# A change to a kernel

A Trainium2 kernel in raw Bass. Each change is traced through the code before it is run; then its result is given, and at the end why.

## The inputs

From the reference program:

~~~python
kernel_name = 'mk_gnn_resnorm_d4_gnn_r32_0ad430'
~~~

The reference program's inputs, by name, type and shape:

~~~text
x: float32 [3125, 128]
src: int32 [53125]
dst: int32 [53125]
edge_attr_20: float32 [53125, 20]
edge_attr_64: float32 [53125, 64]
edge_weight: float32 [53125]
L0_gnn_eps: float32 [4]
L0_gnn_W1: float32 [4, 32, 128]
L0_gnn_b1: float32 [4, 32]
L0_gnn_g1: float32 [4, 32]
L0_gnn_bt1: float32 [4, 32]
L0_gnn_W2: float32 [4, 32, 32]
L0_gnn_b2: float32 [4, 32]
L0_gnn_g2: float32 [4, 32]
L0_gnn_bt2: float32 [4, 32]
L0_gnn_W3: float32 [4, 128, 32]
L0_gnn_b3: float32 [4, 128]
L1_gnn_W1: float32 [128, 320]
L1_gnn_b1: float32 [128]
L1_gnn_W2: float32 [128, 128]
L1_gnn_b2: float32 [128]
L1_gnn_U1: float32 [128, 256]
L1_gnn_c1: float32 [128]
L1_gnn_U2: float32 [128, 128]
L1_gnn_c2: float32 [128]
L2_gnn_W1: float32 [3, 128, 256]
L2_gnn_W2: float32 [3, 256, 128]
L2_gnn_gamma: float32 [3, 256]
L2_gnn_beta: float32 [3, 256]
L2_gnn_t: float32 [3]
L3_gnn_W_in: float32 [128, 128]
L3_gnn_b_in: float32 [128]
L3_gnn_W_f: float32 [128, 20]
L3_gnn_b_f: float32 [128]
L3_gnn_W_out: float32 [128, 128]
L3_gnn_b_out: float32 [128]
~~~

## The kernel

This version passes the check below. Parts that the changes do not touch are left out, as marked.

~~~python
import numpy as np
import concourse.bass as bass
import concourse.mybir as mybir
from contextlib import ExitStack
F32, BF16, F16 = mybir.dt.float32, mybir.dt.bfloat16, mybir.dt.float16
I32, I16 = mybir.dt.int32, mybir.dt.int16
ALU = mybir.AluOpType
ACT = mybir.ActivationFunctionType
AX = mybir.AxisListType
N = 3125
E = 53125
D = 128
P = 125
NT = N // P
NC = E // P
CR = 85
CJ = NC // CR
UH = 3
US = 2 * UH
STEPS = (NC + US - 1) // US
WN = 20
NW = (N + WN - 1) // WN
F = 4
WG = 4
NG = (NW + WG - 1) // WG
WCOLS = NT * WN
WBASE = 512
NKEY = NW + NT
SC = 4
KEPT = 9500
PW = 450
PIECES = [(j, j * PW, min(PW, N - j * PW)) for j in range((N + PW - 1) // PW)]
# ... lines 33 to 35 left out
GL, GH = 4, 32
FE, FR = 64, 20
ROW = 24
ONE_C, RCUT_C, DST_C, SRC_C = 20, 21, 22, 23
AL, AH = 3, 256
EPS_MSG = 1e-7
EPS_BN = 1e-5
EPS_LN = 1e-5
# ... lines 44 to 49 stand in the diff
class Steps:
    def __init__(self, eng, sem, base=0, apart=False):
        self.eng, self.sem, self.base, self.n, self.apart = eng, sem, base, 0, apart
    def __call__(self, ins):
        self.n += 1
        ins.then_inc(self.sem, 1)
        self.eng.wait_ge(self.sem, self.base + self.n)
        if self.apart:
            self.eng.nop(nofuse=True)
class Words:
    def __init__(self, region, at=0, end=None):
        self.region, self.at, self.end = region, at, end or region.shape[1]
    def __call__(self, rows, cols, dt=F32):
        words = cols if dt in (F32, I32) else (cols + 1) // 2
        ap = self.region[:, self.at:self.at + words]
        self.at += words
        assert self.at <= self.end, (self.at, self.end)
        return (ap if dt == F32 else ap.bitcast(dt))[0:rows, 0:cols]
def build(nc, a, out):
    ctx = ExitStack()
    with ctx, nc.allow_non_contiguous_dma(reason="small columns"):
        used, held = {}, []
        def sem(name):
            used[name] = used.get(name, 0) + 1
            held.append(nc.alloc_semaphore(f"{name}_{used[name]}"))
            return held[-1]
# ... lines 76 to 80 left out
        adj_all = ctx.enter_context(nc.sbuf_tensor("adj", [P, NT * N + WN - 5], F16))
        adj = adj_all[:, 0:NT * N].rearrange("p (s n) -> p s n", n=N)
        work = ctx.enter_context(nc.sbuf_tensor("work", [128, 4 * N], F32))
        small = ctx.enter_context(nc.sbuf_tensor("small", [128, 1256], F32))
        ranges = ctx.enter_context(nc.sbuf_tensor("ranges", [1, RW], I32))
        ident = ctx.enter_context(nc.sbuf_tensor("ident", [128, 128], F32))
        pay = ctx.enter_context(nc.sbuf_tensor("pay", [P, 2 * SC * ROW], F32))
        ps = ctx.enter_context(nc.psum_tensor("ps", [128, 8, 512], F32))
        T = [work[:, k * N:(k + 1) * N] for k in range(4)]
        p_rows = nc.dram_tensor("p_rows", (N, D), F32, kind="Internal").ap()
        h_rows = nc.dram_tensor("h_rows", (N, D), F32, kind="Internal").ap()
        edge_rows = nc.dram_tensor("edge_rows", (E, ROW), F32, kind="Internal").ap()
        deg_row = nc.dram_tensor("deg_row", (1, N), F32, kind="Internal").ap()
        places = nc.dram_tensor("places", (P, NC), I32, kind="Internal").ap()
        over_d = nc.dram_tensor("over_d", (NC,), I32, kind="Internal").ap()
        x_kept = nc.dram_tensor("x_kept", (D, N), F32, kind="Internal").ap()
        G = dict(nc=nc, a=a, out=out, sem=sem, adj=adj, adj_all=adj_all, over_d=over_d, adj_words=adj_all[:, :].bitcast(F32), work=work, small=small,
                 ranges=ranges, ident=ident, ps=ps, T=T, p_rows=p_rows, h_rows=h_rows, edge_rows=edge_rows,
                 deg_row=deg_row, x_kept=x_kept, pay=pay, places=places)
# ... lines 100 to 113 left out
def load_range(nc, eng, ranges, row, w, steps, size):
    word = eng.value_load(ranges[0:1, bass.ds(w + NT * row, 1)], min_val=0, max_val=(NC << 8) + steps)
    return nc.s_assert_within(word >> 8, 0, NC), nc.s_assert_within(word & 255, 1, steps)
class Passed:
    def __init__(self, nc, eng, steps):
        self.nc, self.eng, self.top = nc, eng, NT * steps
        self.register = eng.alloc_register(f"steps_{nc.get_next_instruction_name()}")
        eng.reg_mov(self.register, 0)
    def now(self):
        return self.nc.s_assert_within(self.eng.snap(self.register, min_val=1, max_val=self.top), 1, self.top)
    def add(self, steps):
        self.eng.reg_add(self.register, self.register, steps)
def first_of_all(q):
    return isinstance(q, int) and q == 0
MAGIC = 12582912.0
def prepare(G, keep):
    nc, a, sem, work, ranges, ident, ps = (G[k] for k in ("nc", "a", "sem", "work", "ranges", "ident", "ps"))
# ... lines 131 to 133 left out
    ROWS = CJ * P
    o_ = Words(work, 0, KEPT)
    dst_i, src_i = o_(CR, ROWS, I32), o_(CR, ROWS, I32)
# ... lines 137 to 140 left out
    place, earlier, chosen, hot = ([o_(P, n, dt) for _ in range(2)] for n, dt in (
# ... lines 142 to 152 left out
    table, tmp, first, steps_n = w_(1, RW), w_(1, NT), w_(1, NT), w_(1, NT)
    NB = NT + NT % 2
    bin_id, bins = w_(P, NB), w_(1, NB + 1)
    before, rest = w_(P, P, BF16), w_(P, P, BF16)
    ident16 = ident[:, :].bitcast(BF16).rearrange("p (c t) -> p c t", t=2)[0:CR, 0:CR, 1]
    s_rows, s_load, s_const, s_v = sem("rows_loaded"), sem("sources_loaded"), sem("constants_ready"), sem("vector_step")
    s_keys, s_keym, s_hot, s_rank = sem("keys_ready"), sem("keys_reduced"), sem("bin_hot"), sem("bin_ranked")
    s_chosen, s_placed, s_bin, s_scan = sem("chosen"), sem("placed"), sem("bin_end_kept"), sem("bin_scanned")
    s_p, s_early = sem("pool_step"), sem("earlier_edges_read_out")
    s_parts, s_pick, s_moved = sem("row_parts_ready"), sem("picks_ready"), sem("chunks_moved")
    s_out, s_over, s_listed = sem("lows_read_out"), sem("list_ready"), sem("list_written")
    MOVES = [(4 + h, h) for h in range(2)]
    HALF = F * NW // 2
    with nc.Block() as block:
        @block.sync
        def _(eng):
            eng.dma_start(dst_i, a["dst"].rearrange("(r c) -> r c", r=CR)).then_inc(s_rows, 16)
            eng.dma_start(src_i, a["src"].rearrange("(r c) -> r c", r=CR)).then_inc(s_rows, 16)
            eng.dma_start(raw_s, a["src_cols"][:, :]).then_inc(s_load, 16)
            eng.wait_ge(s_over, 1)
            eng.dma_start(over_d.rearrange("(r j) -> r j", r=CR), over_i).then_inc(s_listed, 16)
            eng.wait_ge(s_listed, 16)
# ... lines 175 to 335 left out
            def hots(k, h):
                eng.tensor_scalar(hot[k], hi, bin_id[:, bass.ds(h, 1)], None, ALU.is_equal).then_inc(s_hot, 1)
# ... lines 338 to 370 left out
    nc, sem, work, ps, adj_all, adj, places, over_d = (
        G[k] for k in ("nc", "sem", "work", "ps", "adj_all", "adj", "places", "over_d"))
    key_v, low_v, key_c, low_c, over_n, over, place_i = (keep[k] for k in (
        "key_v", "low_v", "key_c", "low_c", "over_n", "over", "place_i"))
# ... lines 375 to 380 left out
    s_const, s_code, s_used, s_kept = sem("constants_ready"), sem("hots_ready"), sem("hots_used"), sem("window_kept")
    s_over, s_x, s_sum, s_added = sem("list_loaded"), sem("listed_hot"), sem("listed_summed"), sem("listed_added")
    s_place = sem("places_saved")
# ... lines 384 to 394 left out
        def _(eng):
            eng.dma_start(over, over_d.rearrange("(o c) -> o c", o=1)).then_inc(s_over, 16)
            eng.dma_start(places[:, :], place_i).then_inc(s_place, 16)
            eng.wait_ge(s_place, 16)
        @block.gpsimd
        def _(eng):
            imprecise = dict(allow_small_or_imprecise_dtypes=True)
            eng.iota(code, pattern=[[1, WCOLS]], base=0, channel_multiplier=0, **imprecise).then_inc(s_const, 1)
            eng.iota(base_w, pattern=[[WBASE, NW]], base=0, channel_multiplier=0, **imprecise).then_inc(s_const, 1)
            eng.memset(adj_all[:, NT * N:NT * N + WN - 5], 0.0).then_inc(s_const, 1)
            eng.iota(low_iota, pattern=[[1, P]], base=0, channel_multiplier=0, **imprecise).then_inc(s_const, 1)
# ... lines 406 to 467 left out
def gin(G):
    nc, a, sem, small, ident, ps, adj, T = (G[k] for k in ("nc", "a", "sem", "small", "ident", "ps", "adj", "T"))
    s_ = Words(small)
# ... lines 471 to 473 left out
    w1l, w1e, w2l, w3l = s_(D, GH), s_(D, GH), s_(GH, GH), s_(GH, D)
# ... lines 475 to 481 left out
    rest = y_(P, NT * GH).rearrange("p (s c) -> p s c", c=GH)
    X, S, zb, h = T[1], T[2], T[3][0:GH, :], T[2][0:GH, :]
    halves = [(0, 0, 16), (1, 16, NT)]
    s_load, s_merge, s_v = sem("weights_loaded"), sem("merge_ready"), sem("vector_step")
    s_wl, s_xa, s_xv = sem("layer_weights_ready"), sem("x_by_scalar"), sem("x_by_vector")
    s_y, s_hi, s_parts = sem("y_ready"), sem("y_high_ready"), sem("y_parts_ready")
# ... lines 488 to 492 left out
    with nc.Block() as block:
        @block.sync
        def _(eng):
            for dst, src in ((T[0], a["x"]), (w1, a["gin_w1"]), (w2, a["gin_w2"]), (w3, a["gin_w3"]),
                             (b3, a["gin_b3"]),
                             (eps, a["gin_eps"].rearrange("(o l) -> o l", o=1).to_broadcast([D, GL]))):
                eng.dma_start(dst, src).then_inc(s_load, 16)
            for i, name in enumerate(("b1", "g1", "bt1", "b2", "g2", "bt2")):
                eng.dma_start(vec[:, i * GL:(i + 1) * GL], a["gin_" + name]).then_inc(s_load, 16)
# ... lines 502 to 587 left out
        def _(eng):
            eng.wait_ge(s_merge, 1)
            with eng.Fori(0, GL) as l:
# ... lines 591 to 613 left out
                for j, c0, cw in PIECES:
# ... lines 615 to 619 left out
                    eng.matmul(ps[0:GH, j, 0:cw], w1e, X[:, c0:c0 + cw], start=False, stop=True).then_inc(s_z[0], 1)
# ... lines 621 to 627 left out
def layernorm(G, save_degree=False):
    nc, sem, small, ident, ps, T, deg_row = (G[k] for k in ("nc", "sem", "small", "ident", "ps", "T", "deg_row"))
    s_ = Words(small)
    ones, epsc, inv = s_(D, D), s_(D, 1), s_(P, NT)
    groups = [(g, range(4 * g, min(NT, 4 * g + 4))) for g in range((NT + 3) // 4)]
    z, d, sq = T[1], T[2], T[3]
    s_const, s_z, s_mean, s_d, s_sq = (sem(n) for n in ("constants_ready", "residual_added", "mean_ready",
# ... lines 635 to 637 left out
    with nc.Block() as block:
        @block.sync
        def _(eng):
            if save_degree:
                eng.dma_start(deg_row[:, :], T[2][3 * GH:3 * GH + 1, :]).then_inc(s_deg, 16)
                eng.wait_ge(s_deg, 16)
        @block.vector
        def _(eng):
            eng.memset(epsc, EPS_LN)
            eng.memset(ones, 1.0 / D).then_inc(s_const, 1)
# ... lines 648 to 651 left out
            for j, c0, cw in PIECES:
                eng.wait_ge(s_mean, j + 1)
                eng.tensor_tensor(d[:, c0:c0 + cw], z[:, c0:c0 + cw], ps[:, j, 0:cw], ALU.subtract).then_inc(s_d, 1)
# ... lines 655 to 661 left out
        def _(eng):
            eng.wait_ge(s_const, 1)
# ... lines 664 to 672 left out
            for g, tiles in groups:
                for i, s in enumerate(tiles):
                    ins = eng.matmul(ps[:, g, i * P:(i + 1) * P], inv[:, s:s + 1].to_broadcast([P, D]),
                                     ident[0:P, 0:P], start=True, stop=True)
                ins.then_inc(s_spread, 1)
        @block.scalar
        def _(eng):
            for j, c0, cw in PIECES:
                eng.wait_ge(s_d, j + 1)
                eng.activation(sq[:, c0:c0 + cw], d[:, c0:c0 + cw], ACT.Square).then_inc(s_sq, 1)
# ... lines 683 to 942 stand in the diff
        @block.sync
        def _(eng):
            for dst, src in ((w2, a["mlp_w2"]), (u1a, a["mlp_u1a"]), (u1b, a["mlp_u1b"]), (u2, a["mlp_u2"]),
                             (b2, a["mlp_b2"].rearrange("(o c) -> o c", o=1)), (deg, deg_row),
                             (c1, a["mlp_c1"].rearrange("(c o) -> c o", o=1)),
                             (c2, a["mlp_c2"].rearrange("(c o) -> c o", o=1))):
                eng.dma_start(dst, src).then_inc(s_load, 16)
            eng.dma_start(x, x_kept[:, :]).then_inc(s_back, 16)
        @block.tensor
        def _(eng):
            eng.wait_ge(s_load, 128)
            for j, c0, cw in PIECES:
                eng.matmul(ps[:, j, 0:cw], w2, R[:, c0:c0 + cw], start=True, stop=False)
                eng.matmul(ps[:, j, 0:cw], b2, deg[:, c0:c0 + cw], start=False, stop=True).then_inc(s_m, 1)
# ... lines 957 to 961 left out
            for j, c0, cw in PIECES:
                eng.wait_ge(s_uo, j + 1)
                eng.matmul(ps[:, j, 0:cw], u2, R[:, c0:c0 + cw], start=True, stop=True).then_inc(s_o, 1)
        @block.vector
        def _(eng):
            for j, c0, cw in PIECES:
                eng.wait_ge(s_m, j + 1)
                eng.tensor_copy(agg[:, c0:c0 + cw], ps[:, j, 0:cw]).then_inc(s_mo, 1)
            for j, c0, cw in PIECES:
                eng.wait_ge(s_o, j + 1)
                eng.tensor_scalar(out[:, c0:c0 + cw], ps[:, j, 0:cw], c2, None, ALU.add)
        @block.scalar
        def _(eng):
            for j, c0, cw in PIECES:
                eng.wait_ge(s_u, j + 1)
                eng.activation(R[:, c0:c0 + cw], ps[:, j, 0:cw], ACT.Relu, bias=c1).then_inc(s_uo, 1)
def genconv(G):
    nc, a, sem, small, ranges, ident, ps, adj, T, x_kept = (
        G[k] for k in ("nc", "a", "sem", "small", "ranges", "ident", "ps", "adj", "T", "x_kept"))
    pay, places, edge_rows = G["pay"], G["places"], G["edge_rows"]
# ... lines 982 to 984 left out
    s_ = Words(small)
    parts = [s_(P, 3 * D, BF16) for _ in range(2)]
    e = [s_(D, P) for _ in range(2)]
    m, rest = s_(D, P), s_(P, D)
# ... lines 989 to 999 left out
    PAIRS = NC // (2 * SC)
    EACH = PAIRS // AL
    MISC = ps[0:P, 7, 0:D]
    s_saved, s_t, s_w1, s_w2 = sem("x_saved"), sem("t_loaded"), sem("w1_loaded"), sem("w2_loaded")
    s_v, s_spread, s_top, s_band = sem("vector_step"), sem("spread_ready"), sem("spread_reduced"), sem("bands_ready")
    s_z, s_e, s_m, s_f = sem("exponents_ready"), sem("exp_ready"), sem("message_ready"), sem("weighted_ready")
    s_tr, s_hi, s_rest, s_mid, s_parts = (sem(n) for n in ("transposed", "high_ready", "rest_ready", "middle_ready",
# ... lines 1007 to 1012 left out
    s_pay, s_sc = [sem(f"edges_loaded_{b}") for b in "ab"], [sem(f"edges_scattered_{b}") for b in "ab"]
# ... lines 1014 to 1018 left out
    def tiles(eng, body):
# ... lines 1020 to 1228 left out
                        def body(s, k, first, last):
                            high(q, s, k, first)
                            if not last and not (isinstance(s, int) and s >= 23):
                                exponential(q, s + 2, k, False)
# ... lines 1233 to 1271 left out
                        def transpose(s, k):
                            n = r * (2 * NT) + q * NT + s
                            eng.wait_ge(s_e, n + 1) if q == 0 else eng.wait_ge(s_f, r * NT + s + 2)
                            eng.wait_ge(s_parts, n + 1)
                            eng.transpose(MISC, e[k], ident[:, :]).then_inc(s_tr, 1)
# ... lines 1277 to 1324 left out
def interaction(G):
    nc, a, sem, work, small, ranges, ident, ps, T = (
        G[k] for k in ("nc", "a", "sem", "work", "small", "ranges", "ident", "ps", "T"))
    h_rows, edge_rows = G["h_rows"], G["edge_rows"]
    x, S = T[0], T[2]
    S_late = work[:, 2 * N - P:3 * N]
    HALVES = range(2)
# ... lines 1332 to 1334 left out
    dst_i = free(P, NC + 1, I32)
    groups = [(g, range(4 * g, min(NT, 4 * g + 4))) for g in range((NT + 3) // 4)]
    stage = [free(P, 4 * D) for _ in groups]
    gathered, pre, soft, msg, hot = ([free(P, UH * n) for _ in HALVES] for n in (D, D, D, D, P))
    attr_t = [free(UH * ROW, P) for _ in HALVES]
    attr, rel, rcut = free(P, US * ROW), free(P, US), free(P, US)
    iota, tile_lo, idx = free(P, P), free(P, NT), [free(P, UH, I32) for _ in HALVES]
    b_in, zero, w_f = free(P, D), free(1, D, BF16), free(UH * ROW, UH * D)
    s_ = Words(small)
# ... lines 1344 to 1346 left out
    s_load, s_const, s_er, s_dst = sem("weights_loaded"), sem("constants_ready"), sem("edge_rows_loaded"), sem("dst_ready")
    s_rows, s_h, s_hrow, s_wz = sem("rows_ready"), sem("h_read_out"), sem("h_rows_written"), sem("weights_zeroed")
    s_st, s_rel, s_hot, s_agg = sem("attributes_staged"), sem("places_ready"), sem("hots_ready"), sem("edges_summed")
    s_idx, s_g, s_tr, s_at, s_prod, s_pre, s_min, s_exp, s_ln, s_soft, s_msg = (
        [sem(f"{n}_{h}") for h in "ab"] for n in (
            "index_ready", "rows_gathered", "transposed", "attributes_ready", "filter_product", "filter_read_out",
            "bounded", "exp_ready", "log_ready", "softplus_ready", "message_ready"))
    s_half, s_tile, s_ev = sem("half_ready"), sem("tile_summed"), sem("tile_read_out")
    A_MAX = 40.0
    half = s_(D, 1)
    SUM, PROD, TRANS = ps[:, 7, 0:P], [ps[0:P, h, 0:UH * D] for h in HALVES], [ps[0:UH * ROW, 2 + h, 0:P] for h in HALVES]
    WEIGHTS = 16 * (2 + 2 * UH)
    s_in, s_one = sem("input_weights_loaded"), sem("rows_completed")
    def units(eng, body, first=None, second=None):
        def at(start, u):
            return nc.s_assert_within(start + u * US, 0, NC + 1 - US)
# ... lines 1363 to 1373 left out
        return eng.snap(register, min_val=1, max_val=NT * STEPS)
    with nc.Block() as block:
# ... lines 1376 to 1452 left out
            def hots(q):
                eng.wait_ge(s_agg, q + 1)
                for k in range(US):
                    ins = eng.tensor_scalar(hot[k // UH][:, k % UH * P:(k % UH + 1) * P], iota, rel[:, k:k + 1],
                                            rcut[:, k:k + 1], ALU.is_equal, ALU.mult)
                ins.then_inc(s_hot, 1)
# ... lines 1459 to 1489 left out
        def _(eng):
            eng.wait_ge(s_half, 1)
            def evacuate(w):
                eng.wait_ge(s_tile, w + 1)
                eng.activation(S_late[:, bass.ds(w * P, P)], SUM, ACT.Copy).then_inc(s_ev, 1)
# ... lines 1495 to 1510 left out
        def _(eng):
# ... lines 1512 to 1526 left out
            def closed():
                eng.matmul(SUM[:, 0:1], zero, zero[:, 0:1], start=False, stop=True,
                           skip_group_check=True).then_inc(s_tile, 1)
            def front(q):
                eng.wait_ge(s_st, q + 1)
                for h in HALVES:
                    eng.transpose(TRANS[h], attr[:, h * UH * ROW:(h + 1) * UH * ROW], ident[0:P, 0:P]).then_inc(s_tr[h], 1)
                for h in HALVES:
                    eng.wait_ge(s_at[h], q + 1)
                    eng.wait_ge(s_pre[h], q + 1)
                    eng.matmul(PROD[h], attr_t[h], w_f, start=True, stop=True).then_inc(s_prod[h], 1)
            def totals(q):
                eng.wait_ge(s_hot, q + 1)
# ... lines 1540 to 1545 left out
            def first(w, c, q):
# ... lines 1547 to 1549 left out
            def second(w, c, q):
                front(q)
                eng.wait_ge(s_ev, w + 1)
# ... lines 1553 to 1555 left out
            def body(w, c, q):
                front(q)
                totals(q)
# ... lines 1559 to 1567 left out
        def _(eng):
            for j, c0, cw in PIECES:
                eng.matmul(ps[:, j, 0:cw], w_out, S[:, c0:c0 + cw], start=True, stop=True).then_inc(s_o, 1)
        @block.scalar
        def _(eng):
            for j, c0, cw in PIECES:
                eng.wait_ge(s_m, j + 1)
                eng.activation(e[:, c0:c0 + cw], e[:, c0:c0 + cw], ACT.Exp).then_inc(s_e, 1)
            for j, c0, cw in PIECES:
                eng.wait_ge(s_e, j + 1)
                eng.activation(e[:, c0:c0 + cw], e[:, c0:c0 + cw], ACT.Ln, bias=half, scale=0.5).then_inc(s_l, 1)
# ... lines 1579 to 1589 left out
def store(G):
    nc, sem, T, out = G["nc"], G["sem"], G["T"], G["out"]
    s_out = sem("stored")
    with nc.Block() as block:
        @block.sync
        def _(eng):
            eng.dma_start(out[:, :], T[0]).then_inc(s_out, 16)
            eng.wait_ge(s_out, 16)
# ... lines 1598 to 1608 stand in the diff
             gin_w3=i["L0_gnn_W3"].transpose(2, 0, 1).reshape(GH, GL * D),
             gin_b3=i["L0_gnn_b3"].T, gin_eps=i["L0_gnn_eps"])
    for n in ("b1", "g1", "bt1", "b2", "g2", "bt2"):
        r["gin_" + n] = i["L0_gnn_" + n].T
    w1, u1 = i["L1_gnn_W1"].T, i["L1_gnn_U1"].T
    r.update(mlp_w1a=w1[:D], mlp_w1b=w1[D:2 * D], mlp_w1e=w1[2 * D:], mlp_b1=i["L1_gnn_b1"],
             mlp_w2=i["L1_gnn_W2"].T, mlp_b2=i["L1_gnn_b2"], mlp_u1a=u1[:D], mlp_u1b=u1[D:],
             mlp_c1=i["L1_gnn_c1"], mlp_u2=i["L1_gnn_U2"].T, mlp_c2=i["L1_gnn_c2"])
    gb = np.stack([i["L2_gnn_gamma"].reshape(AL, 2, D), i["L2_gnn_beta"].reshape(AL, 2, D)], axis=1)
    r.update(agg_w1=i["L2_gnn_W1"].transpose(1, 0, 2).reshape(D, AL * AH),
             agg_w2=i["L2_gnn_W2"].reshape(AL * 2, D, D).transpose(1, 0, 2),
             agg_vec=gb.transpose(3, 0, 1, 2).reshape(D, AL * 4), agg_t=i["L2_gnn_t"])
    r.update(int_w_in=i["L3_gnn_W_in"].T, int_b_in=i["L3_gnn_b_in"], int_w_f=i["L3_gnn_W_f"].T,
             int_b_f=i["L3_gnn_b_f"], int_w_out=i["L3_gnn_W_out"].T, int_b_out=i["L3_gnn_b_out"])
    return {k: np.ascontiguousarray(v) for k, v in r.items()}
# ... lines 1624 to 1634 left out
~~~

## The check

Each version is built for the chip and then run in the instruction-level simulator with its race detector on. The run must end, and the outputs must be finite and agree with the reference within bounds. A version can fail by a data race, a semaphore race, a deadlock, NaN or inf, wrong values, a read of memory that it has not written, or a refusal by the build. The simulator fills memory that was never written with NaN and refuses most reads of bytes that still belong to an earlier tile.

## Change 1, to the kernel above

~~~diff
--- before.py
+++ after.py
@@ -44,6 +44,14 @@
 BAND = 64.0
 REACH = 70.0
 LOG2 = float(np.log(2.0))
+EW, PAIR = 128, 2
+PAIRS = -(-E // (PAIR * EW))
+TP = PAIRS // 2
+MW = 64
+MT = -(-N // MW)
+VISITS = PAIRS + MT - 1
+KB, RING, LAG = 4, 4, 2
+assert PAIRS == 2 * TP and VISITS == 256 and N - (MT - 1) * MW < MW
 R_DST, R_SRC, R_BAND = range(3)
 RW = 2 * NT + 6
 assert STEPS < 256
@@ -683,260 +691,300 @@
             eng.wait_ge(s_const, 1)
             eng.wait_ge(s_var, 1)
             eng.activation(inv, ps[0:P, 7, 0:NT], ACT.Sqrt, bias=epsc[0:P, :]).then_inc(s_sd, 1)
-def walk(nc, eng, ranges, row, body, end):
-    def at(start, u):
-        return nc.s_assert_within(start + u * US, 0, NC + 1 - US)
-    passed = Passed(nc, eng, STEPS)
-    start, count = load_range(nc, eng, ranges, row, 0, STEPS, US)
-    body(0, at(start, 0), 0, True)
-    with eng.Fori(1, count) as u:
-        body(0, at(start, u), nc.s_assert_within(u, 1, STEPS), False)
-    passed.add(count)
-    with eng.Fori(1, NT) as w:
-        start, count = load_range(nc, eng, ranges, row, w, STEPS, US)
-        before = passed.now()
-        body(w, at(start, 0), before, True)
-        with eng.Fori(1, count) as u:
-            body(w, at(start, u), before + u, False)
-        passed.add(count)
-    end(passed.now())
 def edge_mlp(G):
-    nc, a, sem, work, small, ranges, ident, ps, T, p_rows, deg_row, x_kept = (
-        G[k] for k in ("nc", "a", "sem", "work", "small", "ranges", "ident", "ps", "T", "p_rows", "deg_row", "x_kept"))
-    x, R = T[0], T[2]
-    gathered = [T[0][0:P, h * UH * D:(h + 1) * UH * D] for h in range(2)]
-    HALVES = range(2)
-    q_rows = work[0:P, 4 * N - NT * D:4 * N].rearrange("p (s c) -> p s c", c=D)
-    r_ = Words(work, N, 2 * N)
-    src_i, dst_f = r_(P, NC + 1, I32), r_(P, NC + 1)
-    row_ring = r_(P, US * D)
-    rows = [row_ring[:, h * UH * D:(h + 1) * UH * D] for h in HALVES]
-    stage = [T[2][0:P, g * 512:(g + 1) * 512] for g in range(5)] + [row_ring[:, 0:512], row_ring[:, 512:640]]
-    hots = r_(P, US * P)
-    hot = [hots[:, h * UH * P:(h + 1) * UH * P] for h in HALVES]
-    dst_i = hots[:, 0:NC].bitcast(I32)
-    setup = Words(small)
-    wa, wb, b1 = setup(D, D), setup(D, D), setup(P, D)
-    hot16 = [r_(P, UH * P, BF16) for _ in HALVES]
-    q_part = [r_(P, D, BF16) for _ in range(3)]
-    tile_lo, iota = r_(P, NT), r_(P, P)
-    idx = [r_(P, UH, I32) for _ in HALVES]
+    nc, a, sem, work, small, ident, ps, T, p_rows, deg_row, x_kept, pay = (
+        G[k] for k in ("nc", "a", "sem", "work", "small", "ident", "ps", "T", "p_rows", "deg_row", "x_kept", "pay"))
+    x = T[0]
+    groups = [(g, range(4 * g, min(NT, 4 * g + 4))) for g in reversed(range((NT + 3) // 4))]
+    quads = [(g, range(4 * g, min(MT, 4 * g + 4))) for g in reversed(range((MT + 3) // 4))]
+    NGR, NQ = len(groups), len(quads)
+    l_ = Words(work)
+    gathered, dst_f = l_(EW, RING * PAIR * D), l_(EW, PAIR * PAIRS)
+    rows = [l_(EW, PAIR * D) for _ in range(2)]
+    kmat = [l_(128, PAIR * EW) for _ in range(KB)]
+    node_id, iota = l_(MW, MT), l_(EW, MW)
+    QW_AT, R_AT = 4 * N - MT * MW - MT * D, 4 * N - MT * MW
+    assert l_.at <= QW_AT
+    qw = work[:, QW_AT:R_AT]
+    qw3 = qw.rearrange("p (w c) -> p w c", c=D)
+    R = work[:, R_AT:4 * N]
+    stage = {g: work[0:P, R_AT + 512 * g:R_AT + 512 * g + len(t) * D] for g, t in groups[1:]}
+    stage[NGR - 1] = pay[0:P, 0:D]
+    HELD = 8
+    h_ = Words(work, QW_AT + 2 * D, QW_AT + HELD * D)
+    passed = h_(TP, 2 * VISITS, BF16)
     s_ = Words(small)
-    attr = [s_(FE, UH * P) for _ in HALVES]
-    zero = small[FE:FE + 1, UH * P:UH * P + D].bitcast(BF16)[:, 0:D]
-    w1e = s_(FE, D)
-    hot_t = [s_(P, UH * P, BF16) for _ in HALVES]
-    groups = [(g, range(4 * g, min(NT, 4 * g + 4))) for g in range((NT + 3) // 4)]
-    s_load, s_const, s_dst = sem("weights_loaded"), sem("constants_ready"), sem("dst_ready")
-    s_rows, s_p, s_q, s_prow = sem("rows_ready"), sem("p_read_out"), sem("q_read_out"), sem("p_rows_written")
-    s_idx, s_g, s_attr, s_h16, s_tr, s_ht, s_h32, s_prod, s_add, s_relu, s_tot = (
-        [sem(f"{n}_{h}") for h in "ab"] for n in (
-            "index_ready", "rows_gathered", "attributes", "hots_ready", "hots_transposed", "hots_t_ready",
-            "hots_widened", "products_ready", "preactivation", "relu_ready", "half_summed"))
-    s_kept, s_split, s_parts = sem("x_kept"), sem("split_step"), sem("q_parts_ready")
-    s_tile, s_ev = sem("tile_summed"), sem("tile_read_out")
-    SUM, PROD = ps[:, 7, 0:P], [ps[0:P, h, 0:UH * D] for h in HALVES]
-    TRANS = [ps[:, 2 + h, :].bitcast(BF16)[0:P, 0:UH * 128].rearrange("p (k e) -> p k e", e=128)[:, :, 0:P]
-             for h in HALVES]
-    ident16 = ident[:, :].bitcast(BF16).rearrange("p (c t) -> p c t", t=2)[0:P, 0:P, 1]
+    src_i = s_(EW, PAIR * PAIRS, I32)
+    hot_all = s_(EW, 2 * PAIR * MW)
+    hot = [hot_all[:, b * PAIR * MW:(b + 1) * PAIR * MW] for b in range(2)]
+    wa, b1 = hot_all[:, 0:D], hot_all[0:MW, 0:D]
+    wb = hot_all[:, D:2 * D]
+    iota_v = s_(TP, VISITS)
+    visit = iota_v[0:1, :].bitcast(I32)
+    done = s_(1, PAIRS, I32)
+    done_f = done.bitcast(F32)
+    tile_lo = s_(EW, MT)
+    last, group_id = s_(TP, 2, I32), s_(TP, 2)
+    last_f = last.bitcast(F32)
+    one16 = s_(TP, 1, BF16)
+    PROD = [ps[0:EW, b, 0:PAIR * D] for b in range(2)]
+    SUM = [ps[:, 4 + b, 0:MW] for b in range(2)]
+    PASSED = ps[0:1, 3, 0:VISITS]
+    s_last, s_w, s_b1, s_kept, s_src, s_dst = (sem(n) for n in (
+        "last_edges_loaded", "weights_loaded", "bias_loaded", "x_kept", "sources_loaded", "targets_loaded"))
+    s_const, s_place, s_qw, s_w1e, s_late = (sem(n) for n in (
+        "constants_ready", "places_ready", "tile_cleared", "w1e_loaded", "late_w1e_loaded"))
+    s_rows, s_p, s_prow, s_qrow, s_q = (sem(n) for n in (
+        "p_product", "p_read_out", "p_rows_written", "q_product", "q_read_out"))
+    s_t, s_pass, s_count, s_tab, s_f, s_clear = (sem(n) for n in (
+        "table_step", "passed_ready", "passed_counted", "visits_ready", "targets_ready", "sums_cleared"))
+    s_km = [sem(f"edges_loaded_{b}") for b in range(KB)]
+    s_g = [sem(f"rows_gathered_{b}") for b in range(RING)]
+    s_ht, s_prod, s_gd, s_add, s_relu, s_hot, s_tot, s_r = (sem(n) for n in (
+        "hots_by_node", "preactivation", "groups_gathered", "rows_added", "relu_ready", "hots_by_edge", "pair_summed",
+        "tile_added"))
+    def pair_of(v):
+        return nc.s_assert_within(v & 255, 0, PAIRS - 1)
+    def tile_of(v):
+        return nc.s_assert_within(v >> 8, 0, MT - 1)
+    def load_visit(eng, v):
+        at = v if isinstance(v, int) else nc.s_assert_within(v, 0, VISITS - 1)
+        return eng.value_load(visit[0:1, bass.ds(at, 1)], min_val=0, max_val=((MT - 1) << 8) + PAIRS - 1)
+    def quads_of(eng, body):
+        body(0, True, False)
+        with eng.Fori(1, VISITS // KB - 1) as i:
+            body(i * KB, False, False)
+        body(VISITS - KB, False, True)
     with nc.Block() as block:
         @block.sync
         def _(eng):
-            for dst, src in ((src_i[:, 0:NC], a["src_cols"]), (dst_i, a["dst_cols"]), (wa, a["mlp_w1a"]),
-                             (wb, a["mlp_w1b"]),
-                             (b1, a["mlp_b1"].rearrange("(o c) -> o c", o=1).to_broadcast([P, D]))):
-                eng.dma_start(dst, src).then_inc(s_load, 16)
-            eng.dma_start(x_kept[:, :], x).then_inc(s_kept, 16)
+            e3 = a["dst_all"][0:PAIR * EW * PAIRS].rearrange("(g e) -> g e", e=PAIR * EW)[:, PAIR * EW - 1:PAIR * EW]
+            eng.dma_start(last, e3.rearrange("(p j) e -> p (j e)", j=2)).then_inc(s_last, 16)
+            eng.dma_start(done, e3.rearrange("g e -> e g")).then_inc(s_last, 16)
+            eng.dma_start(wa, a["mlp_w1a"]).then_inc(s_w, 16)
+            eng.dma_start(wb, a["mlp_w1b"]).then_inc(s_w, 16)
+            eng.dma_start(src_i, a["src_all"]).then_inc(s_src, 16)
+            eng.wait_ge(s_rows, NGR)
+            eng.dma_start(b1, a["mlp_b1"].rearrange("(o c) -> o c", o=1).to_broadcast([MW, D])).then_inc(s_b1, 16)
             p_view = p_rows.rearrange("(s p) c -> p s c", p=P)
-            for g, tiles in groups:
-                eng.wait_ge(s_p, g + 1)
+            for n, (g, tiles) in enumerate(groups):
+                eng.wait_ge(s_p, n + 1)
                 eng.dma_start(p_view[:, tiles[0]:tiles[-1] + 1, :],
                               stage[g].rearrange("p (s c) -> p s c", c=D)).then_inc(s_prow, 16)
-            eng.wait_ge(s_rows, len(groups))
-            eng.wait_ge(s_q, len(groups))
-            eng.dma_start(w1e, a["mlp_w1e"]).then_inc(s_load, 16)
-            def body(w, c, q, opens):
-                for h in HALVES:
-                    if not first_of_all(q):
-                        eng.wait_ge(s_prod[h], q)
-                    eng.dma_start(attr[h], a["edge_attr_64"][:, bass.ds((c + h * UH) * P, UH * P)]).then_inc(s_attr[h], 16)
-            walk(nc, eng, ranges, R_DST, body, lambda q: None)
+            eng.wait_ge(s_qrow, NQ)
+            eng.wait_ge(s_kept, 16)
+            eng.dma_start(dst_f.bitcast(I32), a["dst_cols_all"]).then_inc(s_dst, 16)
+            eng.wait_ge(s_count, 1)
+            eng.dma_start(qw3[FE:128, 0:HELD, :],
+                          a["mlp_w1e"].unsqueeze(1).to_broadcast([FE, HELD, D])).then_inc(s_late, 16)
+            eng.wait_ge(s_tab, 1)
+            def body(v0, first, end):
+                for b in range(KB):
+                    v = v0 + b
+                    g = pair_of(load_visit(eng, v))
+                    eng.wait_ge(s_prod, v + 1)
+                    eng.dma_start(kmat[b][0:MW, :].bitcast(I32),
+                                  a["dst_all"].rearrange("(o e) -> o e", o=1)[:, bass.ds(g * (PAIR * EW), PAIR * EW)]
+                                  .to_broadcast([MW, PAIR * EW])).then_inc(s_km[b], 16)
+                    eng.dma_start(kmat[b][MW:128, :],
+                                  a["edge_attr_64"][:, bass.ds(g * (PAIR * EW), PAIR * EW)]).then_inc(s_km[b], 16)
+            quads_of(eng, body)
         @block.gpsimd
         def _(eng):
             imprecise = dict(allow_small_or_imprecise_dtypes=True)
-            eng.iota(tile_lo, pattern=[[P, NT]], base=0, channel_multiplier=0, **imprecise).then_inc(s_const, 1)
-            eng.iota(iota, pattern=[[1, P]], base=0, channel_multiplier=0, **imprecise).then_inc(s_const, 1)
-            eng.memset(src_i[:, NC:NC + 1], 0)
-            eng.memset(dst_f[:, NC:NC + 1], -1.0).then_inc(s_const, 1)
-            eng.wait_ge(s_load, 96)
-            eng.wait_ge(s_prow, 16 * len(groups))
+            eng.iota(group_id, pattern=[[1, 2]], base=0, channel_multiplier=2, **imprecise).then_inc(s_const, 1)
+            eng.iota(iota_v, pattern=[[1, VISITS]], base=0, channel_multiplier=0, **imprecise).then_inc(s_const, 1)
+            eng.memset(one16, 1.0).then_inc(s_const, 1)
+            eng.iota(tile_lo, pattern=[[MW, MT]], base=0, channel_multiplier=0, **imprecise).then_inc(s_const, 1)
+            eng.memset(qw3[0:MW, MT - 1, :], 0.0).then_inc(s_qw, 1)
+            eng.wait_ge(s_qrow, NQ)
             eng.wait_ge(s_kept, 16)
-            def body(w, c, q, opens):
-                for h in HALVES:
-                    if not first_of_all(q):
-                        eng.wait_ge(s_add[h], q)
+            eng.iota(node_id, pattern=[[MW, MT]], base=0, channel_multiplier=1, **imprecise).then_inc(s_place, 1)
+            eng.iota(iota, pattern=[[1, MW]], base=0, channel_multiplier=0, **imprecise).then_inc(s_place, 1)
+            eng.wait_ge(s_src, 16)
+            eng.wait_ge(s_tab, 1)
+            eng.wait_ge(s_prow, 16 * NGR)
+            for g in range(PAIRS + LAG):
+                if g < PAIRS:
+                    if g >= RING:
+                        n = eng.value_load(done[0:1, g - RING:g - RING + 1], min_val=1, max_val=VISITS)
+                        eng.wait_ge(s_add, nc.s_assert_within(n, 1, VISITS) + 2)
                         eng.nop(nofuse=True)
-                    eng.tensor_copy(idx[h], src_i[:, bass.ds(c + h * UH, UH)]).then_inc(s_idx[h], 1)
-                    eng.wait_ge(s_idx[h], q + 1)
+                    for k in range(PAIR):
+                        at = (g % RING * PAIR + k) * D
+                        c = g * PAIR + k
+                        eng.indirect_dma_start(gathered[:, at:at + D], None, p_rows[:, :],
+                                               bass.IndirectOffsetOnAxis(ap=src_i[:, c:c + 1], axis=0)
+                                               ).then_inc(s_g[g % RING], 16)
+                if g >= LAG:
+                    eng.wait_ge(s_g[(g - LAG) % RING], 16 * PAIR * ((g - LAG) // RING + 1))
+                    eng.nop(nofuse=True).then_inc(s_gd, 1)
+        @block.vector
+        def _(eng):
+            step = Steps(eng, s_t)
+            def tiles_of(out):
+                step(eng.tensor_scalar(out, out, 1.0 / MW, 0.5 / MW - 0.5, ALU.mult, ALU.add))
+                step(eng.tensor_scalar(out, out, MAGIC, -MAGIC, ALU.add, ALU.add))
+            eng.wait_ge(s_last, 32)
+            eng.wait_ge(s_const, 4)
+            step(eng.tensor_copy(last_f, last))
+            tiles_of(last_f)
+            step(eng.tensor_tensor(last_f, last_f, group_id, ALU.add))
+            for j in range(2):
+                ins = eng.tensor_scalar(passed[:, j * VISITS:(j + 1) * VISITS], iota_v, last_f[:, j:j + 1], None,
+                                        ALU.is_gt)
+            ins.then_inc(s_pass, 1)
+            step(eng.tensor_copy(done_f, done))
+            tiles_of(done_f)
+            step(eng.scalar_tensor_tensor(done_f, iota_v[0:1, 0:PAIRS], 1.0, done_f, ALU.add, ALU.add))
+            step(eng.tensor_copy(done, done_f))
+            eng.wait_ge(s_count, 1)
+            step(eng.tensor_scalar(iota_v[0:1, :], iota_v[0:1, :], 256.0, None, ALU.mult))
+            eng.scalar_tensor_tensor(visit, PASSED, -255.0, iota_v[0:1, :], ALU.mult, ALU.add).then_inc(s_tab, 1)
+            eng.wait_ge(s_b1, 16)
+            eng.wait_ge(s_qw, 1)
+            for n, (g, tiles) in enumerate(quads):
+                w0, n_w, tall = tiles[0], len(tiles), min(MW, N - tiles[0] * MW)
+                eng.wait_ge(s_qrow, n + 1)
+                eng.tensor_tensor(qw3[0:tall, w0:w0 + n_w, :],
+                                  ps[0:tall, 4 + g % 4, 0:n_w * D].rearrange("p (s c) -> p s c", c=D),
+                                  b1[0:tall, :].unsqueeze(1).to_broadcast([tall, n_w, D]), ALU.add).then_inc(s_q, 1)
+            eng.wait_ge(s_dst, 16)
+            eng.tensor_copy(dst_f, dst_f.bitcast(I32)).then_inc(s_f, 1)
+            eng.wait_ge(s_prow, 16 * NGR)
+            eng.memset(R, 0.0).then_inc(s_clear, 1)
+            for s in (s_add, s_r):
+                for _ in range(2):
+                    eng.nop(nofuse=True).then_inc(s, 1)
+            eng.wait_ge(s_place, 2)
+            eng.wait_ge(s_tab, 1)
+            eng.wait_ge(s_f, 1)
+            eng.wait_ge(s_q, NQ)
+            eng.wait_ge(s_clear, 1)
+            eng.nop(nofuse=True)
+            def hots(v, b, word, i):
+                g, w = pair_of(word), tile_of(word)
+                eng.wait_ge(s_km[b], i)
+                eng.nop(nofuse=True)
+                eng.tensor_scalar(kmat[b][0:MW, :], kmat[b][0:MW, :].bitcast(I32), node_id[:, bass.ds(w, 1)], None,
+                                  ALU.is_equal).then_inc(s_ht, 1)
+                eng.wait_ge(s_tot, v + 1)
+                eng.nop(nofuse=True)
+                for k in range(PAIR):
+                    ins = eng.tensor_scalar(hot[b % 2][:, k * MW:(k + 1) * MW], iota, tile_lo[:, bass.ds(w, 1)],
+                                            dst_f[:, bass.ds(g * PAIR + k, 1)], ALU.add, ALU.is_equal)
+                ins.then_inc(s_hot, 1)
+            def add(v, b, word):
+                g = pair_of(word)
+                eng.wait_ge(s_gd, g + 1)
+                eng.wait_ge(s_prod, v + KB + 1)
+                eng.wait_ge(s_tot, v + 1)
+                eng.nop(nofuse=True)
+                eng.tensor_tensor(rows[b % 2], PROD[b % 2],
+                                  gathered[:, bass.ds((g & (RING - 1)) * (PAIR * D), PAIR * D)],
+                                  ALU.add).then_inc(s_add, 1)
+            def collect(v, b, word):
+                w = tile_of(word)
+                eng.wait_ge(s_tot, v + 3)
+                eng.wait_ge(s_r, v + 2)
+                eng.nop(nofuse=True)
+                r = R[:, bass.ds(w * MW, MW)]
+                eng.tensor_tensor(r, r, SUM[b % 2], ALU.add).then_inc(s_r, 1)
+            def body(v0, first, end):
+                words = {0: load_visit(eng, v0)}
+                if first:
+                    hots(0, 0, words[0], 32)
+                else:
+                    words[-1] = load_visit(eng, v0 - 1)
+                for b in range(KB):
+                    v = v0 + b
+                    if b < KB - 1 or not end:
+                        words[b + 1] = load_visit(eng, v + 1)
+                        n = (v0 // KB if isinstance(v0, int) else v0 >> 2) + (b + 1) // KB
+                        hots(v + 1, (b + 1) % KB, words[b + 1], n * 32 + 32)
+                    add(v, b, words[b])
+                    if b or not first:
+                        collect(v - 1, (b - 1) % KB, words[b - 1])
+                if end:
+                    collect(VISITS - 1, KB - 1, words[KB - 1])
+            quads_of(eng, body)
+        @block.scalar
+        def _(eng):
+            eng.dma_start(x_kept[:, :], x).then_inc(s_kept, 16)
+            eng.dma_start(qw3[FE:128, HELD:MT, :],
+                          a["mlp_w1e"].unsqueeze(1).to_broadcast([FE, MT - HELD, D])).then_inc(s_w1e, 16)
+            for n, (g, tiles) in enumerate(groups):
+                eng.wait_ge(s_rows, n + 1)
+                eng.activation(stage[g], ps[0:P, g % 4, 0:len(tiles) * D], ACT.Copy).then_inc(s_p, 1)
+            def body(v0, first, end):
+                for b in range(KB):
+                    eng.wait_ge(s_add, v0 + (b + 3))
                     eng.nop(nofuse=True)
-                    for k in range(UH):
-                        eng.indirect_dma_start(gathered[h][:, k * D:(k + 1) * D], None, p_rows[:, :],
-                                               bass.IndirectOffsetOnAxis(ap=idx[h][:, k:k + 1], axis=0)
-                                               ).then_inc(s_g[h], 16)
-            walk(nc, eng, ranges, R_DST, body, lambda q: None)
-        @block.vector
-        def _(eng):
-            eng.wait_ge(s_load, 80)
-            eng.tensor_copy(dst_f[:, 0:NC], dst_i).then_inc(s_dst, 1)
-            for g, tiles in groups:
-                n = len(tiles)
-                eng.wait_ge(s_rows, g + 1)
-                eng.tensor_tensor(q_rows[:, tiles[0]:tiles[-1] + 1, :],
-                                  ps[0:P, 4 + g % 4, 0:n * D].rearrange("p (s c) -> p s c", c=D),
-                                  b1.unsqueeze(1).to_broadcast([P, n, D]), ALU.add).then_inc(s_q, 1)
-            eng.wait_ge(s_dst, 1)
-            eng.wait_ge(s_q, len(groups))
-            eng.memset(zero, 0.0).then_inc(s_const, 1)
-            eng.wait_ge(s_const, 4)
-            def hots_of(w, c, q, h):
-                if not first_of_all(q):
-                    eng.wait_ge(s_tr[h], q)
-                    eng.wait_ge(s_h32[h], q)
-                for k in range(UH):
-                    ins = eng.tensor_scalar(hot16[h][:, k * P:(k + 1) * P], iota, tile_lo[:, bass.ds(w, 1)],
-                                            dst_f[:, bass.ds(c + h * UH + k, 1)], ALU.add, ALU.is_equal)
-                ins.then_inc(s_h16[h], 1)
-            def add(n, h):
-                eng.wait_ge(s_prod[h], n)
-                eng.wait_ge(s_g[h], n * (16 * UH))
-                if h == 1 or not isinstance(n, int):
-                    eng.wait_ge(s_tot[h], n - 1 + h)
-                eng.tensor_tensor(rows[h], PROD[h], gathered[h], ALU.add).then_inc(s_add[h], 1)
-            def split(w, q):
-                rest = q_rows[:, bass.ds(w, 1), :].rearrange("p o c -> p (o c)")
-                if not first_of_all(q):
-                    for h in HALVES:
-                        eng.wait_ge(s_prod[h], q)
-                    eng.nop(nofuse=True)
-                for k in range(2):
-                    eng.tensor_copy(q_part[k], rest).then_inc(s_split, 1)
-                    eng.wait_ge(s_split, w * 4 + 2 * k + 1)
-                    eng.tensor_tensor(rest, rest, q_part[k], ALU.subtract).then_inc(s_split, 1)
-                    eng.wait_ge(s_split, w * 4 + 2 * k + 2)
-                    eng.nop(nofuse=True)
-                eng.tensor_copy(q_part[2], rest).then_inc(s_parts, 1)
-            def transposed(q, h):
-                eng.wait_ge(s_tr[h], q + 1)
-                if not first_of_all(q):
-                    eng.wait_ge(s_prod[h], q)
-                eng.tensor_copy(hot_t[h].rearrange("p (k e) -> p k e", e=P), TRANS[h]).then_inc(s_ht[h], 1)
-            def body(w, c, q, opens):
-                for h in HALVES:
-                    hots_of(w, c, q, h)
-                if not first_of_all(q):
-                    add(q, 1)
-                if opens:
-                    split(w, q)
-                for h in HALVES:
-                    transposed(q, h)
-                add(q + 1, 0)
-            walk(nc, eng, ranges, R_DST, body, lambda q: add(q, 1))
-        @block.scalar
-        def _(eng):
-            for g, tiles in groups:
-                eng.wait_ge(s_rows, g + 1)
-                eng.activation(stage[g], ps[0:P, g % 4, 0:len(tiles) * D], ACT.Copy).then_inc(s_p, 1)
-            eng.wait_ge(s_dst, 1)
-            def relu(n, h):
-                eng.wait_ge(s_add[h], n)
-                eng.activation(rows[h], rows[h], ACT.Relu).then_inc(s_relu[h], 1)
-            def widen(q, h):
-                eng.wait_ge(s_h16[h], q + 1)
-                if h == 1 or not first_of_all(q):
-                    eng.wait_ge(s_tot[h], q + h)
-                eng.activation(hot[h], hot16[h], ACT.Copy).then_inc(s_h32[h], 1)
-            def evacuate(w):
-                eng.wait_ge(s_tile, w)
-                at = nc.s_assert_within(w * P - P, 0, N - P) if not isinstance(w, int) else w * P - P
-                eng.activation(R[:, bass.ds(at, P)], SUM, ACT.Copy).then_inc(s_ev, 1)
-            def body(w, c, q, opens):
-                if not first_of_all(q):
-                    relu(q, 1)
-                widen(q, 0)
-                if opens and not first_of_all(q):
-                    evacuate(w)
-                widen(q, 1)
-                relu(q + 1, 0)
-            walk(nc, eng, ranges, R_DST, body, lambda q: relu(q, 1))
-            evacuate(NT)
+                    eng.activation(rows[b % 2], rows[b % 2], ACT.Relu).then_inc(s_relu, 1)
+            quads_of(eng, body)
         @block.tensor
         def _(eng):
-            eng.wait_ge(s_load, 80)
-            for g, tiles in groups:
-                if g >= 4:
-                    eng.wait_ge(s_p, g - 3)
-                    eng.wait_ge(s_q, g - 3)
-                for b, w in ((g % 4, wa), (4 + g % 4, wb)):
-                    for i, s in enumerate(tiles):
-                        ins = eng.matmul(ps[0:P, b, i * D:(i + 1) * D], x[:, s * P:(s + 1) * P], w,
-                                         start=True, stop=True)
+            eng.wait_ge(s_w, 32)
+            for n, (g, tiles) in enumerate(groups):
+                if n >= 4:
+                    eng.wait_ge(s_p, n - 3)
+                for i, s in enumerate(tiles):
+                    ins = eng.matmul(ps[0:P, g % 4, i * D:(i + 1) * D], x[:, s * P:(s + 1) * P], wa, start=True, stop=True)
                 ins.then_inc(s_rows, 1)
-            eng.wait_ge(s_p, len(groups))
-            eng.wait_ge(s_q, len(groups))
-            eng.wait_ge(s_const, 4)
-            eng.wait_ge(s_load, 96)
-            eng.nop(nofuse=True).then_inc(s_tot[1], 1)
-            def boundary(start):
-                n = P if start else 1
-                return eng.matmul(SUM[:, 0:n], zero, zero[:, 0:n], start=start, stop=not start, skip_group_check=True)
-            def products(q, h):
-                eng.wait_ge(s_ht[h], q + 1)
-                if not first_of_all(q):
-                    eng.wait_ge(s_add[h], q)
-                eng.wait_ge(s_attr[h], q * 16 + 16)
-                for k in range(UH):
-                    out = PROD[h][:, k * D:(k + 1) * D]
-                    for part in q_part:
-                        eng.matmul(out, hot_t[h][:, k * P:(k + 1) * P], part, start=part is q_part[0], stop=False)
-                    ins = eng.matmul(out, attr[h][:, k * P:(k + 1) * P], w1e, start=False, stop=True)
-                ins.then_inc(s_prod[h], 1)
-            def total(n, h):
-                eng.wait_ge(s_h32[h], n)
-                eng.wait_ge(s_relu[h], n)
-                for k in range(UH):
-                    ins = eng.matmul(SUM, rows[h][:, k * D:(k + 1) * D], hot[h][:, k * P:(k + 1) * P],
-                                     start=False, stop=False, skip_group_check=True)
-                ins.then_inc(s_tot[h], 1)
-            def body(w, c, q, opens):
-                for h in HALVES:
-                    eng.wait_ge(s_h16[h], q + 1)
-                    if not first_of_all(q):
-                        eng.wait_ge(s_ht[h], q)
-                    for k in range(UH):
-                        ins = eng.transpose(TRANS[h][:, k, :], hot16[h][:, k * P:(k + 1) * P], ident16)
-                    ins.then_inc(s_tr[h], 1)
-                if not first_of_all(q):
-                    total(q, 1)
-                    if opens:
-                        boundary(False).then_inc(s_tile, 1)
-                if opens:
-                    eng.wait_ge(s_parts, w + 1)
-                products(q, 0)
-                products(q, 1)
-                if opens:
-                    if not first_of_all(q):
-                        eng.wait_ge(s_ev, w)
-                        eng.nop(nofuse=True)
-                    boundary(True)
-                total(q + 1, 0)
-            def end(q):
-                total(q, 1)
-                boundary(False).then_inc(s_tile, 1)
-            walk(nc, eng, ranges, R_DST, body, end)
+            for n, (g, tiles) in enumerate(quads):
+                if n >= 4:
+                    eng.wait_ge(s_q, n - 3)
+                if n == 3:
+                    eng.wait_ge(s_p, NGR)
+                    eng.wait_ge(s_pass, 1)
+                    for j in range(2):
+                        tall = TP - j
+                        ins = eng.matmul(PASSED, one16[0:tall, :], passed[0:tall, j * VISITS:(j + 1) * VISITS],
+                                         start=j == 0, stop=j == 1)
+                    ins.then_inc(s_count, 1)
+                for i, w in enumerate(tiles):
+                    tall = min(MW, N - w * MW)
+                    ins = eng.matmul(ps[0:tall, 4 + g % 4, i * D:(i + 1) * D], x[:, w * MW:w * MW + tall], wb,
+                                     start=True, stop=True)
+                ins.then_inc(s_qrow, 1)
+            for s, n in ((s_prod, KB), (s_tot, 2)):
+                for _ in range(n):
+                    eng.nop(nofuse=True).then_inc(s, 1)
+            eng.wait_ge(s_q, NQ)
+            eng.wait_ge(s_w1e, 16)
+            eng.wait_ge(s_late, 16)
+            eng.wait_ge(s_tab, 1)
+            eng.nop(nofuse=True)
+            def products(v, b):
+                w = tile_of(load_visit(eng, v))
+                eng.wait_ge(s_ht, v + 1)
+                eng.wait_ge(s_add, v + 1)
+                eng.nop(nofuse=True)
+                for k in range(PAIR):
+                    ins = eng.matmul(PROD[b % 2][:, k * D:(k + 1) * D], kmat[b][:, k * EW:(k + 1) * EW],
+                                     qw[:, bass.ds(w * D, D)], start=True, stop=True)
+                ins.then_inc(s_prod, 1)
+            def total(v, b):
+                eng.wait_ge(s_hot, v + 1)
+                eng.wait_ge(s_relu, v + 1)
+                eng.wait_ge(s_r, v + 1)
+                eng.nop(nofuse=True)
+                for k in range(PAIR):
+                    ins = eng.matmul(SUM[b % 2], rows[b % 2][:, k * D:(k + 1) * D], hot[b % 2][:, k * MW:(k + 1) * MW],
+                                     start=k == 0, stop=k == PAIR - 1)
+                ins.then_inc(s_tot, 1)
+            def body(v0, first, end):
+                if first:
+                    products(0, 0)
+                for b in range(KB):
+                    if b < KB - 1 or not end:
+                        products(v0 + b + 1, (b + 1) % KB)
+                    total(v0 + b, b)
+            quads_of(eng, body)
     n_ = Words(small)
     w2, u1a, u1b, u2 = (n_(D, D) for _ in range(4))
     b2, c1, c2 = n_(1, D), n_(D, 1), n_(D, 1)
-    deg, agg, out = T[3][0:1, :], T[1], T[1]
+    deg, agg, out = T[1][0:1, :], T[1], T[1]
     s_load, s_back, s_m, s_mo = (sem(n) for n in ("weights_loaded", "x_back", "messages_ready", "messages_read_out"))
     s_u, s_uo, s_o = sem("hidden_ready"), sem("hidden_read_out"), sem("update_ready")
     with nc.Block() as block:
@@ -1598,11 +1646,15 @@
 def layout(inputs):
     i = {k: np.asarray(v) for k, v in inputs.items()}
     cols = lambda v: v.reshape(NC, P).T
-    spare = lambda v: np.concatenate([v, np.zeros((v.shape[0], (STEPS * US - NC) * P), v.dtype)], axis=1)
+    over = PAIRS * PAIR * EW - E
+    spare = lambda v: np.concatenate([v, np.zeros((v.shape[0], over), v.dtype)], axis=1)
+    src_all = np.concatenate([i["src"], np.zeros(over, np.int32)]).astype(np.int32)
+    dst_all = np.concatenate([i["dst"], np.full(over, N, np.int32)]).astype(np.int32)
     bits = lambda v: v.astype(np.int32, copy=False).view(np.float32)[:, None]
     w = i["edge_weight"][:, None]
     pay = np.concatenate([i["edge_attr_20"], np.zeros_like(w), w, bits(i["dst"]), bits(i["src"])], axis=1)
     r = dict(x=i["x"].T, src=i["src"], dst=i["dst"], src_cols=cols(i["src"]), dst_cols=cols(i["dst"]),
+             src_all=src_all.reshape(-1, EW).T, dst_cols_all=dst_all.reshape(-1, EW).T, dst_all=dst_all,
              edge_pay=pay, edge_attr_64=spare(i["edge_attr_64"].T),
              gin_w1=i["L0_gnn_W1"].transpose(2, 0, 1).reshape(D, GL * GH),
              gin_w2=i["L0_gnn_W2"].transpose(2, 0, 1).reshape(GH, GL * GH),
~~~

### Trace

1. The diff in order.
- Constants: PAIRS, TP, MT, VISITS, KB and RING are added.
- `walk` and the old half/window scheme go.
- `edge_mlp` is laid out anew in `work`, `small` and `pay`, with PSUM banks 0–7 and new semaphores.
- New streams for sync, gpsimd, vector, scalar and tensor replace the old ones.
- `deg` moves from `T[3]` to `T[1]`.
- `layout` adds `src_all`, `dst_all`, `dst_cols_all` and shortens the `edge_attr_64` padding.

2. Constants. PAIRS = ceil(53125/256) = 208, TP = 104, MT = ceil(3125/64) = 49, VISITS = 208+48 = 256. The last tile has 3125−3072 = 53 < 64 nodes. Both asserted equalities hold.

3. Space in `small`, in words: 416 + 256 + 256 + 208 + 49 + 2 + 2 + 1 = 1190, against 1256. In `work`: gathered 1024, dst_f 416, rows 512, kmat 1024, node_id 49, iota 64, total 3089. `QW_AT` = 12500 − 3136 − 6272 = 3092, so the assert holds. `R_AT` = 9364. `passed` takes 256 words from 3348, ending at 3604, inside its limit 4116. Stages g = 0..5 end at 9364+3072, inside 12500; g = 6 sits in `pay`.

4. Overlaps with x. `x = T[0]` is `work` columns 0 to 3124. The `l_` buffers (0–3088) lie on x, and so does the start of `qw`: tile 0 is columns 3092–3219, of which 3092–3124 are still x. Readers of x are the P and Q matmuls and `eng.dma_start(x_kept[:, :], x).then_inc(s_kept, 16)` on the scalar queue. Each writer over x needs both finished.

5. Writers on x, one at a time.
- Sync's `dst_f` DMA follows `wait_ge(s_qrow, NQ)` and `wait_ge(s_kept, 16)`. Closed. The late w1e DMA into tiles 0–7, partitions 64–127, and the kmat DMAs come after it on that queue. Closed.
- Gpsimd's `node_id` and `iota` follow the same two waits, and so do the gathers. Closed.
- Scalar's early w1e DMA starts at tile 8, column 4116. It is not on x.
- Vector's last quad is g = 0: `eng.tensor_tensor(qw3[0:tall, w0:w0 + n_w, :], ...)` with w0 = 0, tall = 64, writing partitions 0–63, columns 3092–3603. It waits `s_qrow >= 13`, which covers the matmuls. What orders it after the x_kept read?

6. Every wait of vector before that write: `s_last 32`, `s_const 4`, its own `s_t`, `s_count 1`, `s_b1 16`, `s_qw 1`, `s_qrow`. Their sources are as follows.
- `s_last` and `s_b1` are sync DMAs issued before sync's `wait_ge(s_kept, 16)`.
- `s_const` and `s_qw` come from gpsimd instructions ahead of its `s_kept` wait.
- `s_count` and `s_qrow` come from tensor, which waits `s_w`, `s_p`, `s_q` and `s_pass`.
- `s_p` comes from scalar activations. Scalar issued the x_kept DMA earlier on its stream, but never waits `s_kept`.

The Trainium skill, on DMA engines, states that the ordering available is the completion semaphore; an issue earlier on a queue is not completion. So no chain reaches `s_kept`. The DMA reads x[0:64, 3092:3125] while vector may write the same bytes. The access pair is unordered.

7. Could a later vector wait cover it? `wait_ge(s_dst, 16)`, which does follow `s_kept` through sync, stands after the quad loop. It orders the R clearing and the main loop, not the tile 0 write. The suspicion stands.

8. PSUM setup. P groups use banks 0–3 and free them by `s_p n-3`; Q quads use 4–7 and free them by `s_q n-3`. PASSED in bank 3 comes after `s_p NGR`. PROD (0, 1) and SUM (4, 5) come after `s_q NQ`. No collision here.

9. Visit table. `last_f` = tile + group. PASSED counts groups with g + t < v, leaving out group 207 by `TP - j`. `visit` = 256v − 255p = 256(v−p) + p. At v = 255 this gives pair 207, tile 48. `done[g]` = g + t + 1, so `s_add >= done + 2` means visit g+t has been added. The in-place passes are separated by `step`.

10. Main loop, v = 0, 5 and 255.
- `products(v)` needs `s_ht v+1` and `s_add v+1`. The seed of 2 lets v = 0 and 1 go; at v = 5, `s_add` 6 means add 3 is done, freeing the same bank.
- `add(v)` needs `s_prod v+5` (seed 4) and `s_tot v+1` (total v−2 done, rows free).
- `total(v)` needs `s_r v+1`, collect v−2 done. Collect v needs `s_tot v+3`.
- Vector's hots(v+1) needs total v−1, whose add v−1 and collect v−3 are already behind it. At 255 no further hots is called and the last collect follows. No cycle appears.
- `s_km[b]` gets 32 per visit, and the next pair of DMAs waits `s_prod` of visit v−4, itself after the wait on `s_km`. So increments do not mix.

11. Gather ring. Group g waits for `done[g-4]`, and `s_gd` for g is raised after issuing g+2, which needs only group g−2 finished. Progress holds. How many registers 204 unrolled `value_load` calls take is not printed.

12. Padding edges carry dst 3125, tile 48, slot 53. `qw3[53, 48]` is the zero memset, waited through `s_qw`, and the sum lands in R column 3125, past N. Values remain finite.

13. Tail block. `deg` lies in `T[1]` row 0, off R (from 9364). `agg` piece j overwrites deg piece j only after `s_m j+1`, when that matmul has read it.

14. Weighing. The table, ring and loop counts close. The tile 0 write of `qw` over the last 33 columns of x has no ordering with the x_kept DMA on any path. A detector that follows semaphores should report it whatever the timing. Forecast: a data race in SBUF between vector and the scalar-queue DMA.

Verdict before the run: it fails with a data race (chance of passing: 8 in 100).

### Result

The version failed with a data race.

~~~text
RaceCondition: Single-core race (core 0)
WRITE(work) without proper synchronization with prior op READ(work) that updates x_kept_1 to 16, but this WRITE only waited on x_kept_1 >= 0 since its last clear or decrement (231 increments before that are not counted). The prior op is SDMA packets on HWDGE queue of Activation (qActDynamicHW) engines 0,1,2,3,4,5,6,7,8,9,10,11,12,13,14,15 (#0 on engine 0).
Prior Instruction I-7892 : ACT DMACopy out=[dt.float32@x_kept_set:[[3125, 128], [1, 3125]]] in=[dt.float32@work_set:[[12500, 128], [1, 3125]]] queue=qActDynamicHW mode=Copy oob_is_err=True cce_op=AluOpType.bypass single_packet=False ant_dge_precooked=True  update:S[x_kept_1]+=16
Current Instruction I-6770 : DVE TensorTensor wait:S[q_product_1]>=13 out=[dt.float32@work_set+3092:[[12500, 64], [1, 512]]] in=[dt.float32@ps_set+2048:[[4096, 64], [1, 512]], dt.float32@small_set+416:[[1256, 64], [0, 4], [1, 128]]] op=AluOpType.add  update:S[q_read_out_1]++1
~~~

## Trying a fix

Steps 5 to 7 found it: I-6770 is vector's quad g = 0 write of `qw3` from column 3092, waiting `q_product_1` >= 13; I-7892 is the `x_kept` read of `work` columns 0 to 3124. Vector needs `s_kept` 16 before the quad loop, not after it.

~~~diff
--- before.py
+++ after.py
@@ -843,4 +843,5 @@
             eng.scalar_tensor_tensor(visit, PASSED, -255.0, iota_v[0:1, :], ALU.mult, ALU.add).then_inc(s_tab, 1)
             eng.wait_ge(s_b1, 16)
+            eng.wait_ge(s_kept, 16)
             eng.wait_ge(s_qw, 1)
             for n, (g, tiles) in enumerate(quads):
~~~

The wait for all 16 increments puts the completed DMA read before every `qw3` write by vector. Scalar issues that DMA first in its stream, depending on nothing vector does, so no cycle arises; no other DMA raises `s_kept`, and no space total changes. The other writers over x already wait for it. The remaining risk is a second fault behind the first, since the long visit loop has not been shown clean. Chance of passing: 82 in 100.

The patched version passed the check.

The run confirms that ordering vector's `qw3` writes after the `x_kept` read clears the race and that no second fault shows in the simulator; the patched version was not run on a chip. The fault is cured, with more order than needed. "before the quad loop" is not required: the wait could stand inside the loop, before quad g = 0. The other twelve quads touch no column of x and give up their overlap with the DMA read.

## Why change 1 failed

The deciding rule is in the Trainium skill on DMA engines: data is known to have moved only when the full completion increment has arrived.

In the earlier kernel `q_rows` began at 12500 − 3200 = 9300, off x, and the gpsimd gathers over x waited on `s_kept`.

A chip could be harmed: a DMA still reading could save `qw` values in `x_kept`, and `eng.dma_start(x, x_kept[:, :])` brings them back. Whether the timing on a chip makes it happen was not tested.

The trace in hindsight. Steps 4 to 7 decided it, and they hold: step 4 found the shared columns, step 6 listed the waits of the vector stream without reaching `s_kept`, and step 7 showed that `wait_ge(s_dst, 16)` comes too late.

Step 11 left open the registers of the 204 unrolled `value_load` calls; the patched version, with those lines unchanged, settles that for the build. It also shows no second fault behind steps 8 to 13 in the simulator.

To carry over. When a change places a buffer over any bytes that a DMA may still be reading, check column by column that each engine writing the overlap, not just some, reaches the DMA's completion semaphore before its first write there.
